# A change to a kernel

A Trainium2 kernel in Tile for eight cores. Each change is traced through the code before it is run; then its result is given, and at the end why.

## The inputs

From the reference program:

~~~python
kernel_name = 'mk_seq_preln_d1_jaxref_r4_40e712'
~~~

The reference program's inputs, by name, type and shape, before any split over the cores:

~~~text
L0_attn_x: bfloat16 [8, 512, 256]
L0_attn_ln1_w: bfloat16 [256]
L0_attn_ln1_b: bfloat16 [256]
L0_attn_q_w: bfloat16 [64, 256]
L0_attn_q_b: bfloat16 [64]
L0_attn_k_w: bfloat16 [64, 256]
L0_attn_k_b: bfloat16 [64]
L0_attn_v_w: bfloat16 [256, 256]
L0_attn_v_b: bfloat16 [256]
L0_attn_o_w: bfloat16 [256, 256]
L0_attn_o_b: bfloat16 [256]
L0_attn_ln2_w: bfloat16 [256]
L0_attn_ln2_b: bfloat16 [256]
L0_attn_f1_w: bfloat16 [1024, 256]
L0_attn_f1_b: bfloat16 [1024]
L0_attn_f2_w: bfloat16 [256, 1024]
L0_attn_f2_b: bfloat16 [256]
L0_ffn_W_fc: bfloat16 [1024, 256]
L0_ffn_ln_w: bfloat16 [1024]
L0_ffn_ln_b: bfloat16 [1024]
L0_ffn_W_proj: bfloat16 [256, 1024]
~~~

## The kernel

This version passes the check below.

~~~python
from contextlib import ExitStack
import concourse.bass as bass
import concourse.tile as tile
from concourse import mybir
from concourse.libnrt import get_dma_mask_from_physical, logical_to_physical_core_id
FP = mybir.dt.float32
BF = mybir.dt.bfloat16
ACT = mybir.ActivationFunctionType
ALU = mybir.AluOpType
AX = mybir.AxisListType
PSUM = bass.MemoryType.PSUM
GROUP = [list(range(8))]
EPS = 1e-5
CORES = ("core_a", "core_b", "hbm")
def input_shard_spec():
    return {
        "L0_attn_x": (CORES, None, None),
        "L0_attn_f1_w": (CORES, None),
        "L0_attn_f1_b": (CORES,),
        "L0_attn_f2_w": (None, CORES),
        "L0_ffn_W_fc": (CORES, None),
        "L0_ffn_W_proj": (None, CORES),
        "L0_ffn_ln_w": (CORES,),
        "L0_ffn_ln_b": (CORES,),
    }
def kernel(tc, ins, outs):
    nc = tc.nc
    with (
        tc.tile_pool(name="const", bufs=1) as cp,
        tc.tile_pool(name="work", bufs=2) as wp,
        tc.tile_pool(name="ptr", bufs=2, space=PSUM) as ptr,
        tc.tile_pool(name="pmm", bufs=4, space=PSUM) as pmm,
        tc.tile_pool(name="psm", bufs=2, space=PSUM) as psm,
    ):
        body(tc, nc, ins, outs, cp, wp, ptr, pmm, psm)
class InOrder:
    def __init__(self, tc, eng):
        self.tc, self.eng, self.last = tc, eng, None
    def pin(self, ins):
        if self.last is not None:
            self.tc.add_manual_dep(
                ins.ins, self.last.ins.name,
                mybir.DependencyInfo(mybir.DependencyClass.NoSync, mybir.DependencyReason.DATA),
                reason="keep_in_program_order",
            )
        self.last = ins
        return ins
    def __getattr__(self, name):
        f = getattr(self.eng, name)
        def call(*a, **k):
            return self.pin(f(*a, **k))
        return call
def body(tc, nc, ins, outs, cp, wp, ptr, pmm, psm):
    out = outs[0]
    x = ins["L0_attn_x"]
    g = lambda n: ins["L0_attn_" + n]
    V, S, G, T, Y = (InOrder(tc, e) for e in (nc.vector, nc.scalar, nc.gpsimd, nc.tensor, nc.sync))
    plan = []
    st8 = {}
    def at(t, fn, *a):
        plan.append((t, len(plan), fn, a))
    ident = cp.tile([128, 128], BF, name="ident")
    G.memset(ident[:], 1.0)
    G.affine_select(out=ident[:], in_=ident[:], compare_op=ALU.is_equal, fill=0.0, base=0,
                    pattern=[[1, 128]], channel_multiplier=-1)
    nhalf = cp.tile([128, 4], FP, name="nhalf")
    V.memset(nhalf[:], -0.5)
    ones = cp.tile([128, 128], BF, name="ones")
    V.memset(ones[:], 1.0)
    onesf = cp.tile([128, 128], FP, name="onesf")
    V.memset(onesf[:], 1.0)
    vt = cp.tile([128, 4, 257], BF, name="vt")
    V.memset(vt[:, :, 256:257], 1.0)
    xs = cp.tile([128, 4, 256], BF, name="xs")
    xsrc = x[0, :, :].rearrange("(c p) d -> p c d", p=128)
    ow = cp.tile([128, 2, 256], BF, name="ow")
    vw = cp.tile([128, 2, 256], BF, name="vw")
    qk = cp.tile([128, 256], BF, name="qk")
    f1n = cp.tile([128, 256], BF, name="f1n")
    f2n = cp.tile([128, 2, 128], BF, name="f2n")
    fpn = cp.tile([128, 2, 256], BF, name="fpn")
    obr = cp.tile([128, 256], BF, name="obr")
    f2br = cp.tile([128, 256], BF, name="f2br")
    va = cp.tile([128, 5], BF, name="va")
    vo = cp.tile([128, 2], BF, name="vo")
    vb = cp.tile([128, 7], BF, name="vb")
    def col(t, i, v, n, eng):
        eng.dma_start(t[:, i:i + n], v[:].rearrange("(k p) -> p k", k=n))
    with nc.allow_non_contiguous_dma(reason="vector columns"):
        Y.dma_start(xs[:, 0, :], xsrc[:, 0, :])
        Y.dma_start(qk[0:64, :], g("q_w")[:, :])
        Y.dma_start(qk[64:128, :], g("k_w")[:, :])
        Y.dma_start(ow[:], g("o_w")[:, :].rearrange("(k p) d -> p k d", p=128))
        Y.dma_start(vw[:], g("v_w")[:, :].rearrange("(k p) d -> p k d", p=128))
        Y.dma_start(xs[:, 1, :], xsrc[:, 1, :])
        col(vo, 0, g("v_b"), 2, Y)
        Y.dma_start(xs[:, 2, :], xsrc[:, 2, :])
        Y.dma_start(xs[:, 3, :], xsrc[:, 3, :])
        Y.dma_start(f1n[:], g("f1_w")[:, :])
        Y.dma_start(f2n[:], g("f2_w")[:, :].rearrange("(k p) h -> p k h", p=128))
        Y.dma_start(obr[:], g("o_b")[:].unsqueeze(0).to_broadcast([128, 256]))
        col(vb, 0, g("ln2_w"), 2, Y)
        col(vb, 2, g("ln2_b"), 2, Y)
        col(vb, 4, g("f1_b"), 1, Y)
        col(vb, 5, ins["L0_ffn_ln_w"], 1, Y)
        col(vb, 6, ins["L0_ffn_ln_b"], 1, Y)
        Y.dma_start(fpn[:, 0, :], ins["L0_ffn_W_fc"][:, :])
        Y.dma_start(fpn[:, 1, :].rearrange("p (k h) -> p k h", k=2),
                    ins["L0_ffn_W_proj"][:, :].rearrange("(k p) h -> p k h", p=128))
        Y.dma_start(f2br[:], g("f2_b")[:].unsqueeze(0).to_broadcast([128, 256]))
        col(va, 0, g("ln1_w"), 2, G)
        col(va, 2, g("ln1_b"), 2, G)
        G.dma_start(va[0:64, 4:5], g("q_b")[:].unsqueeze(1))
        G.dma_start(va[64:128, 4:5], g("k_b")[:].unsqueeze(1))
    mask = cp.tile([128, 128], BF, name="mask")
    identf = cp.tile([128, 128], FP, name="identf")
    def mk_mask():
        G.affine_select(out=mask[:], in_=ones[:], compare_op=ALU.is_ge, fill=0.0, base=0,
                        pattern=[[1, 128]], channel_multiplier=-1)
    gs = cp.tile([128, 2], FP, name="gs")
    gr = cp.tile([128, 8, 2], FP, name="gr")
    m1f = cp.tile([128, 257], FP, name="m1f")
    w12f = cp.tile([128, 8, 257], FP, name="w12f")
    m2f = cp.tile([128, 260], FP, name="m2f")
    w34f = cp.tile([128, 8, 260], FP, name="w34f")
    m1, w12, m2, w34 = (t[:].bitcast(BF) for t in (m1f, w12f, m2f, w34f))
    o = [cp.tile([128, 256], BF, name=f"o{c}") for c in range(4)]
    every = [cp.tile([128, 8, 256], BF, name=f"every{c}") for c in range(4)]
    vaf = cp.tile([128, 6], FP, name="vaf")
    vbf = cp.tile([128, 7], FP, name="vbf")
    qkT = cp.tile([128, 2, 128], BF, name="qkT")
    woT = cp.tile([128, 2, 256], BF, name="woT")
    wvo = cp.tile([128, 2, 256], BF, name="wvo")
    vbo = cp.tile([1, 256], BF, name="vbo")
    def four(shape, dt, nm, n=4):
        return [cp.tile(shape, dt, name=f"{nm}{c}") for c in range(n)]
    xn = four([128, 256], BF, "xn")
    y0 = four([128, 256], BF, "y0")
    xf = four([128, 256], BF, "xf")
    y1 = four([128, 256], FP, "y1")
    res = four([128, 256], FP, "res")
    hn = four([128, 256], BF, "hn")
    x1 = four([128, 256], FP, "x1")
    x1l = four([128, 256], FP, "x1l")
    zn = four([128, 256], BF, "zn")
    xnT = four([128, 2, 128], BF, "xnT")
    hnT = four([128, 2, 256], BF, "hnT", 2)
    znT = four([128, 2, 256], BF, "znT", 2)
    phq = four([64, 128], BF, "phq")
    phk = four([64, 128], BF, "phk")
    g1 = four([128, 8, 256], BF, "g1", 2)
    g2 = four([128, 8, 256], BF, "g2", 2)
    g2s = four([128, 8, 256], BF, "g2s", 2)
    mv0 = four([128, 2], FP, "mv0")
    mv1 = four([128, 2], FP, "mv1")
    mv2 = four([128, 2], FP, "mv2")
    tt = four([128, 4], FP, "tt")
    rs = four([128, 5], FP, "rs")
    csr = cp.tile([128, 256], FP, name="csr")
    lbr = cp.tile([128, 256], FP, name="lbr")
    with ExitStack() as stack:
        def enter():
            st8["cc"] = stack.enter_context(tc.collective(
                replica_groups=GROUP, sems=7,
                shared_outs=[gr[:], w12f[:], w34f[:]] + [e[:] for e in every]))
            for one in st8["cc"].barrier_signals:
                if one.engine == mybir.EngineType.Pool:
                    tc.add_manual_dep(one, G.last.ins.name,
                                      mybir.DependencyInfo(mybir.DependencyClass.NoSync, mybir.DependencyReason.DATA),
                                      reason="keep_in_program_order")
        def bcast(i, dst, src):
            cc = st8["cc"]
            inc = cc.remote_dma_broadcast_einops(dst, src, remote_sem=cc.sems[i], repeat="R p f -> S p R f")
            G.pin(cc.last_trigger)
            cc.wait_inc(cc.sems[i], inc, acquire=[dst])
        def power(c, i):
            G.tensor_tensor(rs[c][:, i:i + 1], tt[c][:, i:i + 1], nhalf[:, 0:1], ALU.pow)
        def bn(src, nm, c):
            st = st8["bn", nm, c] = wp.tile([128, 6], FP, name="bn" + nm, bufs=4)
            V.bn_stats(st[:], src)
        def ag(mv, nm, c, i, m_=1.0, a_=EPS):
            V.bn_aggr(mv[:], st8["bn", nm, c][:])
            V.tensor_scalar(tt[c][:, i:i + 1], mv[:, 1:2], m_, a_, ALU.mult, ALU.add)
        def va_cast():
            V.tensor_copy(vaf[:, 0:5], va[:])
            V.tensor_scalar(vaf[:, 5:6], va[:, 4:5], 1.0, None, ALU.add)
        def vb_cast():
            V.tensor_copy(vbf[:], vb[:])
        def tr2(src):
            p = ptr.tile([128, 2, 128], BF, name="p", tag="tr")
            for k in range(2):
                T.transpose(p[:, k, :], src(k), ident[:])
            return p
        def wo_t(k):
            st8["wo", k] = tr2(lambda m: ow[:, m, k * 128:(k + 1) * 128])
        def wo_e(k):
            S.copy(woT[:, k, :].rearrange("p (m f) -> p m f", m=2), st8["wo", k][:])
        def qk_t():
            st8["qk"] = tr2(lambda k: qk[:, k * 128:(k + 1) * 128])
        def qk_e():
            S.copy(qkT[:], st8["qk"][:])
        def wvo_m():
            for d in range(2):
                p = st8["wvo", d] = pmm.tile([128, 256], FP, name="pw", tag="mm")
                for k in range(2):
                    T.matmul(p[:], vw[:, k, d * 128:(d + 1) * 128], woT[:, k, :], start=k == 0, stop=k == 1)
        def wvo_e():
            S.copy(wvo[:, 0, :], st8["wvo", 0][:])
            V.tensor_copy(wvo[:, 1, :], st8["wvo", 1][:])
        def vbo_m():
            pb = st8["vbo"] = psm.tile([1, 256], FP, name="pb", tag="sm")
            for k in range(2):
                T.matmul(pb[:], vo[:, k:k + 1], woT[:, k, :], start=k == 0, stop=k == 1)
        def vbo_e():
            S.copy(vbo[:], st8["vbo"][:])
        def bn0(c):
            bn(xs[:, c, :], "a", c)
        def ag0(c):
            ag(mv0[c], "a", c, 0, 1.0 + EPS, EPS * EPS)
        def ag0b(c):
            V.tensor_scalar(tt[c][:, 1:2], mv0[c][:, 1:2], EPS, None, ALU.add)
        def xn_(c):
            V.tensor_scalar(xn[c][:], xs[:, c, :], mv0[c][:, 0:1], rs[c][:, 0:1], ALU.subtract, ALU.mult)
        def nm_(c):
            V.tensor_scalar(rs[c][:, 4:5], mv0[c][:, 0:1], rs[c][:, 1:2], -1.0, ALU.mult, ALU.mult)
        def y0_(c):
            S.activation(y0[c][:], xs[:, c, :], ACT.Identity, bias=rs[c][:, 4:5], scale=rs[c][:, 1:2])
        def y0_add(c):
            G.tensor_tensor(y0[c][:], y0[c][:], obr[:], ALU.add)
        def xf_add(c):
            G.tensor_tensor(xf[c][:], xs[:, c, :], f2br[:], ALU.add)
        def xn_t(c):
            st8["xn", c] = tr2(lambda k: xn[c][:, k * 128:(k + 1) * 128])
        def xn_e(c):
            p = st8["xn", c]
            V.tensor_scalar(xnT[c][:, 0, :], p[:, 0, :], vaf[:, 0:1], vaf[:, 2:3], ALU.mult, ALU.add)
            S.activation(xnT[c][:, 1, :], p[:, 1, :], ACT.Identity, bias=vaf[:, 3:4], scale=vaf[:, 1:2])
        def qk_m(c):
            pq = st8["pq", c] = pmm.tile([128, 128], FP, name="pq", tag="mm")
            for k in range(2):
                T.matmul(pq[:], qkT[:, k, :], xnT[c][:, k, :], start=k == 0, stop=k == 1)
        def exp_(c):
            pq = st8["pq", c]
            e = st8["e", c] = wp.tile([128, 128], BF, name="e", bufs=4)
            S.activation(e[:], pq[:], ACT.Exp, bias=vaf[:, 4:5])
            z = st8["z", c] = wp.tile([128, 128], BF, name="z", bufs=4)
            S.activation(z[:], pq[:], ACT.Identity, bias=vaf[:, 5:6])
        def phi_(c):
            e, z = st8["e", c], st8["z", c]
            V.scalar_tensor_tensor(phq[c][:], e[0:64, :], 1.0, z[0:64, :], ALU.min, ALU.max)
            V.scalar_tensor_tensor(phk[c][:], e[64:128, :], 1.0, z[64:128, :], ALU.min, ALU.max)
        def v_m(c):
            p = st8["pv", c] = pmm.tile([128, 256], FP, name="pv", tag="mm")
            for k in range(2):
                T.matmul(p[:], xnT[c][:, k, :], wvo[:, k, :], start=k == 0, stop=False)
            T.matmul(p[:], ones[0:1, 0:128], vbo[:], start=False, stop=True)
        def v_e(c):
            S.copy(vt[:, c, 0:256], st8["pv", c][:])
        def sc_m(c):
            ps = st8["ps", c] = pmm.tile([128, 4, 128], FP, name="ps", tag="mm")
            for j in range(c, -1, -1):
                T.matmul(ps[:, j, :], phk[j][:], phq[c][:], start=True, stop=True)
        def sc_e(c):
            ps = st8["ps", c]
            sc = st8["sc", c] = wp.tile([128, 4, 128], BF, name="sc", bufs=4)
            V.tensor_tensor(sc[:, c, :], ps[:, c, :], mask[:], ALU.mult)
            if c:
                S.copy(sc[:, 0:c, :], ps[:, 0:c, :])
        def av_m(c):
            sc = st8["sc", c]
            pa = st8["pa", c] = pmm.tile([128, 257], FP, name="pa", tag="mm")
            for j in range(c + 1):
                T.matmul(pa[:], sc[:, j, :], vt[:, j, :], start=j == 0, stop=j == c)
        def den_(c):
            pa = st8["pa", c]
            d = st8["den", c] = wp.tile([128, 2], FP, name="den", bufs=4)
            V.tensor_scalar(d[:, 0:1], pa[:, 256:257], 1e-6, None, ALU.add)
            V.reciprocal(d[:, 1:2], d[:, 0:1])
        def y1_(c):
            V.scalar_tensor_tensor(y1[c][:], st8["pa", c][:, 0:256], st8["den", c][:, 1:2], y0[c][:], ALU.mult, ALU.add)
        def bn1(c):
            bn(y1[c][:], "b", c)
        def ag1(c):
            ag(mv1[c], "b", c, 2)
        def res_(c):
            G.tensor_tensor(res[c][:], xf[c][:], y1[c][:], ALU.add)
        def hn_(c):
            V.tensor_scalar(hn[c][:], y1[c][:], mv1[c][:, 0:1], rs[c][:, 2:3], ALU.subtract, ALU.mult)
        def hn_t(c):
            st8["hn", c] = tr2(lambda k: hn[c][:, k * 128:(k + 1) * 128])
        def hn_e(c):
            S.copy(hnT[c // 2][:, :, (c % 2) * 128:(c % 2 + 1) * 128], st8["hn", c][:])
        def f1_t():
            st8["f1"] = tr2(lambda k: f1n[:, k * 128:(k + 1) * 128])
        def f1_e():
            u = st8["f1u"] = wp.tile([128, 2, 128], BF, name="f1u")
            S.copy(u[:], st8["f1"][:])
        def f1_s():
            for k in range(2):
                V.tensor_scalar(m1[:, k * 128:(k + 1) * 128], st8["f1u"][:, k, :], vbf[:, k:k + 1], None, ALU.mult)
        def f1_b():
            pb = st8["f1b"] = psm.tile([128, 1], FP, name="pb", tag="sm")
            for k in range(2):
                T.matmul(pb[:], st8["f1u"][:, k, :], vb[:, 2 + k:3 + k], start=k == 0, stop=k == 1)
        def f1_bv():
            V.tensor_tensor(m1f[:, 256:257], st8["f1b"][:], vbf[:, 4:5], ALU.add)
        def f2_t():
            st8["f2"] = tr2(lambda m: f2n[:, m, :])
        def f2_e():
            S.copy(m1[:, 256:512].rearrange("p (m f) -> p m f", m=2), st8["f2"][:])
        def gamma_sum():
            for i in range(2):
                j = wp.tile([128, 256], BF, name="junk")
                S.activation(j[:], fpn[:, i, :], ACT.Abs, accum_out=gs[:, i:i + 1])
        def q_g():
            gt = st8["gt"] = wp.tile([128, 2], FP, name="gt")
            V.tensor_reduce(gt[:], gr[:].rearrange("p r a -> p a r"), axis=AX.X, op=ALU.add)
        def q_gm():
            gt = st8["gt"]
            pg = st8["pg"] = psm.tile([128, 2], FP, name="pg", tag="sm")
            T.matmul(pg[:], onesf[:], gt[:], start=True, stop=True)
        def q_q():
            pg = st8["pg"]
            th = wp.tile([128, 2, 2], FP, name="th")
            n = 0.5 / (1024 * 256)
            V.tensor_scalar(th[:, 0, :], pg[:], n, 0.5e-6, ALU.mult, ALU.add)
            V.tensor_scalar(th[:, 1, :], pg[:], -n, -0.5e-6, ALU.mult, ALU.add)
            a = wp.tile([128, 2, 256], BF, name="a")
            q = st8["q"] = wp.tile([128, 2, 256], BF, name="q")
            for i in range(2):
                V.tensor_scalar(a[:, i, :], fpn[:, i, :], th[:, 1, i:i + 1], None, ALU.is_lt)
                V.scalar_tensor_tensor(q[:, i, :], fpn[:, i, :], th[:, 0, i:i + 1], a[:, i, :], ALU.is_gt, ALU.subtract)
        def q_t():
            q = st8["q"]
            st8["q0"] = tr2(lambda k: q[:, 0, k * 128:(k + 1) * 128])
            st8["q1"] = tr2(lambda k: q[:, 1, k * 128:(k + 1) * 128])
        def q_e():
            S.copy(m2[:, 0:256].rearrange("p (m f) -> p m f", m=2), st8["q0"][:])
            pu = st8["pu"] = wp.tile([128, 2, 128], BF, name="pu")
            V.tensor_copy(pu[:], st8["q1"][:])
            V.tensor_scalar(m2[:, 256:512].rearrange("p (m f) -> p m f", m=2), pu[:], vbf[:, 5:6], None, ALU.mult)
        def q_c():
            pc = st8["pc"] = psm.tile([128, 2, 2], FP, name="pc", tag="sm")
            for m in range(2):
                T.matmul(pc[:, m, :], st8["pu"][:, m, :], vb[:, 5:7], start=True, stop=True)
        def q_cv():
            V.tensor_copy(m2f[:, 256:260], st8["pc"][:].rearrange("p a b -> p (a b)"))
        def identf_():
            V.tensor_copy(identf[:], ident[:])
        def rows_v():
            ct = st8["ct"] = wp.tile([128, 4], FP, name="ct")
            V.tensor_reduce(ct[:], w34f[:, :, 256:260].rearrange("p r a -> p a r"), axis=AX.X, op=ALU.add)
        def rows_m():
            ct = st8["ct"]
            pr = st8["pr"] = psm.tile([128, 2, 2, 128], FP, name="pr", tag="sm")
            for t in range(2):
                for m in range(2):
                    T.matmul(pr[:, t, m, :], ct[:, 2 * m + t:2 * m + t + 1].to_broadcast([128, 128]), identf[:],
                             start=True, stop=True)
        def rows_e():
            S.copy(csr[:], st8["pr"][:, 0, :, :].rearrange("p a b -> p (a b)"))
            S.copy(lbr[:], st8["pr"][:, 1, :, :].rearrange("p a b -> p (a b)"))
        def f1_up(h, b):
            p = st8["pf", h, b] = pmm.tile([128, 256], FP, name="pf", tag="mm")
            for k in range(2):
                T.matmul(p[:], w12[:, b, k * 128:(k + 1) * 128], hnT[h][:, k, :], start=k == 0, stop=k == 1)
        def g1_(h, b):
            S.activation(g1[h][:, b, :], st8["pf", h, b][:], ACT.Gelu, bias=w12f[:, b, 256:257])
        def f1_down(c):
            h, cs = c // 2, slice((c % 2) * 128, (c % 2 + 1) * 128)
            p = st8["pd", c] = pmm.tile([128, 256], FP, name="pf2", tag="mm")
            for b in range(8):
                T.matmul(p[:], g1[h][:, b, cs], w12[:, b, 256:512], start=b == 0, stop=b == 7)
        def x1_(c):
            V.tensor_tensor(x1[c][:], st8["pd", c][:], res[c][:], ALU.add)
        def bn2(c):
            bn(x1[c][:], "c", c)
        def ag2(c):
            ag(mv2[c], "c", c, 3)
        def zn_(c):
            V.tensor_scalar(zn[c][:], x1[c][:], mv2[c][:, 0:1], rs[c][:, 3:4], ALU.subtract, ALU.mult)
        def zn_t(c):
            st8["zn", c] = tr2(lambda k: zn[c][:, k * 128:(k + 1) * 128])
        def zn_e(c):
            V.tensor_copy(znT[c // 2][:, :, (c % 2) * 128:(c % 2 + 1) * 128], st8["zn", c][:])
        def lb_add(c):
            G.tensor_tensor(x1l[c][:], x1[c][:], lbr[:], ALU.add)
        def f2_up(h, b):
            p = st8["pg2", h, b] = pmm.tile([128, 2, 256], FP, name="pg2", tag="mm")
            for bb in range(2):
                for k in range(2):
                    T.matmul(p[:, bb, :], w34[:, b + bb, k * 128:(k + 1) * 128], znT[h][:, k, :], start=k == 0, stop=k == 1)
        def g2_(h, b):
            S.activation(g2[h][:, b:b + 2, :], st8["pg2", h, b][:], ACT.Gelu)
        def sq(h, b):
            V.tensor_tensor(g2s[h][:, b:b + 2, :], g2[h][:, b:b + 2, :], g2[h][:, b:b + 2, :], ALU.mult)
        def f2_down(c):
            h, cs = c // 2, slice((c % 2) * 128, (c % 2 + 1) * 128)
            psq = st8["psq", c] = psm.tile([128, 2], FP, name="psq", tag="sm")
            for b in range(8):
                T.matmul(psq[:, 0:1], g2[h][:, b, cs], ones[:, 0:1], start=b == 0, stop=b == 7)
            for b in range(8):
                T.matmul(psq[:, 1:2], g2s[h][:, b, cs], ones[:, 0:1], start=b == 0, stop=b == 7)
            p = st8["pp", c] = pmm.tile([128, 256], FP, name="pp", tag="mm")
            for b in range(8):
                T.matmul(p[:], g2[h][:, b, cs], w34[:, b, 256:512], start=b == 0, stop=b == 7)
        def var_(c):
            psq = st8["psq", c]
            q2 = st8["q2", c] = wp.tile([128, 4], FP, name="q2", bufs=4)
            V.tensor_scalar(q2[:, 3:4], psq[:, 0:1], -1.0 / 1024, None, ALU.mult)
            V.tensor_tensor(q2[:, 0:1], q2[:, 3:4], q2[:, 3:4], ALU.mult)
            V.scalar_tensor_tensor(q2[:, 1:2], psq[:, 1:2], 1.0 / 1024, q2[:, 0:1], ALU.mult, ALU.subtract)
            V.tensor_scalar(q2[:, 2:3], q2[:, 1:2], 0.0, EPS, ALU.max, ALU.add)
        def vp_(c):
            q2 = st8["q2", c]
            rr = st8["rr", c] = wp.tile([128, 2], FP, name="rr", bufs=4)
            if c < 2:
                G.tensor_tensor(rr[:, 0:1], q2[:, 2:3], nhalf[:, 0:1], ALU.pow)
            else:
                S.activation(rr[:, 1:2], q2[:, 2:3], ACT.Ln)
                S.activation(rr[:, 0:1], rr[:, 1:2], ACT.Exp, scale=-0.5)
        def o_(c):
            t = wp.tile([128, 256], FP, name="t")
            V.scalar_tensor_tensor(t[:], csr[:], st8["q2", c][:, 3:4], st8["pp", c][:], ALU.mult, ALU.add)
            V.scalar_tensor_tensor(o[c][:], t[:], st8["rr", c][:, 0:1], x1l[c][:], ALU.mult, ALU.add)
        def ln_load():
            S.preload_act_table_set("natural_log_exp_and_others")
        def gelu_load():
            S.preload_act_table_set("gelu_and_others")
        def tail():
            cc = st8["cc"]
            for arm in tc.SwitchCoreId([mybir.EngineType.Pool, mybir.EngineType.SP], n=128):
                rank = arm.logical % 8
                if rank:
                    to = logical_to_physical_core_id(arm.logical - rank)
                    mask_ = get_dma_mask_from_physical(int(arm), to)
                    for c in range(4):
                        cc.remote_dma(every[c][:, rank, :], o[c][:], remote_sem=cc.sems[3 + c], pid=to % 8,
                                      routing_id=arm.pa.rid, dma_engine_mask=mask_)
                else:
                    inc = 0
                    for r in range(1, 8):
                        frm = logical_to_physical_core_id(arm.logical + r)
                        inc += get_dma_mask_from_physical(frm, int(arm)).bit_count()
                    for c in range(4):
                        rows_ = slice(c * 128, (c + 1) * 128)
                        cc.wait_inc(cc.sems[3 + c], inc, acquire=[every[c][:]])
                        nc.sync.dma_start(out[0, rows_, :], o[c][:])
                        nc.sync.dma_start(out[1:8, rows_, :].rearrange("r p d -> p r d"), every[c][:, 1:8, :])
        at(3.6, wo_t, 0)
        at(3.65, wo_t, 1)
        at(3.9, wo_e, 0)
        at(3.9, wo_e, 1)
        at(3.95, wvo_m)
        at(3.0, va_cast)
        at(3.3, qk_t)
        at(3.6, qk_e)
        at(4.0, vbo_m)
        at(4.25, wvo_e)
        at(4.3, vbo_e)
        at(2.9, mk_mask)
        LAG = 1.2
        for c in range(4):
            u = LAG * c
            at(2.2 + u, bn0, c)
            at(2.5 + u, ag0, c)
            at(2.8 + u, ag0b, c)
            at(2.8 + u, power, c, 0)
            at(3.4 + u, power, c, 1)
            at(3.4 + u, xn_, c)
            at(3.8 + u, xn_t, c)
            at(4.2 + u, xn_e, c)
            at(4.6 + u, qk_m, c)
            at(4.8 + u, v_m, c)
            at(4.95 + u, exp_, c)
            at(5.3 + u, v_e, c)
            at(5.35 + u, phi_, c)
            at(5.38 + u, nm_, c)
            at(5.4 + u, y0_, c)
            at(5.7 + u, y0_add, c)
            at(5.75 + u, sc_m, c)
            at(6.0 + u, sc_e, c)
            at(6.4 + u, av_m, c)
            at(6.8 + u, den_, c)
            at(7.0 + u, y1_, c)
            at(7.4 + u, bn1, c)
            at(7.7 + u, ag1, c)
            at(7.5 + u, xf_add, c)
            at(8.0 + u, power, c, 2)
            at(8.1 + u, res_, c)
            at(8.6 + u, hn_, c)
            at(9.0 + u, hn_t, c)
            at(9.3 + u, hn_e, c)
        at(5.6, f1_t)
        at(5.65, f2_t)
        at(5.9, f1_e)
        at(6.1, f2_e)
        at(6.2, vb_cast)
        at(6.3, f1_s)
        at(6.4, f1_b)
        at(6.45, f1_bv)
        at(6.7, bcast, 1, w12f[:], m1f[:])
        at(6.9, gamma_sum)
        at(7.8, bcast, 0, gr[:], gs[:])
        at(12.0, q_g)
        at(12.2, q_gm)
        at(12.4, q_q)
        at(13.6, q_t)
        at(13.9, q_e)
        at(14.3, q_c)
        at(14.4, q_cv)
        at(14.8, bcast, 2, w34f[:], m2f[:])
        for b in range(8):
            for h in range(2):
                at(11.0 + 0.35 * b + 3 * h, f1_up, h, b)
                at(11.3 + 0.35 * b + 3 * h, g1_, h, b)
        for c in range(4):
            u = (c % 2) * 1.1 + (c // 2) * 2.6
            at(16.8 + u, f1_down, c)
            at(17.9 + u, x1_, c)
            at(18.2 + u, bn2, c)
            at(18.5 + u, ag2, c)
            at(18.7 + u, power, c, 3)
            at(19.3 + u, zn_, c)
            at(19.8 + u, zn_t, c)
            at(20.1 + u, zn_e, c)
        at(15.0, identf_)
        at(19.8, rows_v)
        at(19.85, rows_m)
        at(20.2, rows_e)
        for c in range(4):
            at(21.0 + c, lb_add, c)
        for h in range(2):
            for b in range(0, 8, 2):
                at(21.5 + 0.3 * b + 2.6 * h, f2_up, h, b)
                at(21.8 + 0.3 * b + 2.6 * h, g2_, h, b)
                at(22.0 + 0.3 * b + 2.6 * h, sq, h, b)
        for c in range(4):
            u = 1.5 * c
            at(27.0 + u, f2_down, c)
            at(28.0 + u, var_, c)
            at(28.1 + u, vp_, c)
            at(28.2 + u, o_, c)
        at(30.5, ln_load)
        at(10.0, gelu_load)
        at(99.0, tail)
        at(4.0, enter)
        for _, _, fn, a in sorted(plan, key=lambda e: e[:2]):
            fn(*a)
~~~

## The check

Each version is built for the chip and then run in the instruction-level simulator with its race detector on. The run must end, and the outputs must be finite and agree with the reference within bounds. A version can fail by a data race, a semaphore race, a deadlock, NaN or inf, wrong values, a read of memory that it has not written, or a refusal by the build. The simulator fills memory that was never written with NaN and refuses most reads of bytes that still belong to an earlier tile. Tile gives a tile its slot at its first write; tiles of one tag take their slots in the order in which the code first writes them, while other ready work may be reordered; a deadlock over slots is found when the kernel is built.

## Change 1, to the kernel above

~~~diff
--- before.py
+++ after.py
@@ -12,6 +12,28 @@
 GROUP = [list(range(8))]
 EPS = 1e-5
 CORES = ("core_a", "core_b", "hbm")
+AFTER = {"gelu_load": "exp_.3", "ln_load": "g2_.1.0", "enter": "power.0.0"}
+ORDER = """
+identf_ bn0.0 ag0.0 mk_mask ag0b.0 va_cast power.0.0 qk_t qk_e power.0.1 xn_.0 wo_t.1 wo_t.0 wo_e.1 nm_.0
+bn0.1 wo_e.0 xn_t.0 y0_.0 ag0.1 wvo_m bn0.2 xn_e.0 power.1.0 wvo_e ag0.2 vbo_m ag0b.1 xn_.1 power.2.0
+f1_t qk_m.0 vbo_e ag0b.2 power.1.1 bn0.3 f1_e xn_t.1 xn_.2 exp_.0 v_m.0 y0_add.0 ag0.3 xn_e.1 power.3.0
+phi_.0 xn_t.2 v_e.0 nm_.1 qk_m.1 power.2.1 xn_e.2 sc_m.0 xn_.3 v_m.1 exp_.1 vb_cast ag0b.3 sc_e.0 f1_s
+power.3.1 gamma_sum av_m.0 nm_.2 phi_.1 xf_add.0 qk_m.2 xn_t.3 den_.0 y0_.1 sc_m.1 nm_.3 bcast.0 xf_add.2
+y1_.0 f2_t xn_e.3 f1_b sc_e.1 f1_bv y0_add.1 v_e.1 exp_.2 bn1.0 av_m.1 xf_add.1 q_g ag1.0 y0_.3 v_m.3
+den_.1 power.0.2 y0_.2 phi_.2 qk_m.3 y1_.1 y0_add.3 v_e.3 v_m.2 exp_.3 hn_.0 y0_add.2 bn1.1 f2_e sc_m.2
+phi_.3 v_e.2 hn_t.0 bcast.1 q_gm sc_e.2 res_.1 ag1.1 hn_e.0 sc_m.3 q_q res_.0 av_m.2 sc_e.3 power.1.2 q_t
+xf_add.3 q_e den_.2 av_m.3 hn_.1 y1_.2 hn_t.1 res_.2 q_c hn_e.1 den_.3 bn1.2 f1_up.0.4 q_cv y1_.3
+f1_up.0.5 bcast.2 g1_.0.4 ag1.2 f1_up.0.3 res_.3 bn1.3 g1_.0.5 f1_up.0.2 ag1.3 g1_.0.3 power.2.2
+f1_up.0.0 g1_.0.2 power.3.2 f1_up.0.7 hn_.2 f1_up.0.1 g1_.0.0 g1_.0.7 hn_.3 hn_t.2 f1_up.0.6 g1_.0.1
+hn_t.3 hn_e.2 f1_down.1 g1_.0.6 hn_e.3 f1_up.1.6 rows_v f1_up.1.3 x1_.1 f1_up.1.2 g1_.1.6 f1_down.0 bn2.1
+g1_.1.3 g1_.1.2 ag2.1 power.1.3 f1_up.1.0 f1_up.1.1 x1_.0 f1_up.1.4 g1_.1.0 rows_m zn_.1 g1_.1.1 bn2.0
+g1_.1.4 ag2.0 rows_e zn_t.1 f1_up.1.5 power.0.3 f1_up.1.7 zn_e.1 g1_.1.5 f1_down.3 lb_add.1 g1_.1.7 zn_.0
+lb_add.0 zn_t.0 f1_down.2 x1_.3 zn_e.0 bn2.3 lb_add.3 f2_up.0.4 ag2.3 x1_.2 f2_up.0.0 power.3.3 g2_.0.4
+bn2.2 lb_add.2 f2_up.0.2 ag2.2 g2_.0.0 sq.0.4 f2_up.0.6 power.2.3 g2_.0.2 zn_.3 sq.0.0 g2_.0.6 zn_t.3
+zn_.2 sq.0.2 zn_t.2 sq.0.6 f2_down.0 zn_e.2 zn_e.3 var_.0 f2_up.1.6 vp_.0 o_.0 f2_up.1.4 g2_.1.6
+f2_up.1.2 g2_.1.4 sq.1.6 f2_up.1.0 g2_.1.2 sq.1.4 f2_down.1 g2_.1.0 var_.1 sq.1.2 f2_down.3 vp_.1 sq.1.0
+o_.1 var_.3 f2_down.2 var_.2 vp_.3 o_.3 vp_.2 o_.2
+""".split()
 def input_shard_spec():
     return {
         "L0_attn_x": (CORES, None, None),
@@ -545,5 +567,10 @@
         at(10.0, gelu_load)
         at(99.0, tail)
         at(4.0, enter)
-        for _, _, fn, a in sorted(plan, key=lambda e: e[:2]):
+        rank_of = {n: i for i, n in enumerate(ORDER)}
+        def turn(e):
+            key = ".".join([e[2].__name__] + [str(v) for v in e[3] if isinstance(v, int)])
+            after = AFTER.get(key)
+            return rank_of[after] + 0.5 if after else rank_of.get(key, e[0] + 1e4)
+        for _, _, fn, a in sorted(plan, key=turn):
             fn(*a)
~~~

### Trace

1. The diff in order.
   - Hunk 1 adds `AFTER` (three insertion points) and `ORDER` (a list of stage keys). No buffer, shape or tag changes.
   - Hunk 2 replaces `sorted(plan, key=lambda e: e[:2])` by `key=turn`. The key is the function name plus its integer arguments. This reorders every planned stage, so it touches every tile through its program position: tags `tr` (2 slots), `mm` (4), `sm` (2), the buffers `m1f`, `m2f`, `g1`, `g2`, `g2s`, and the collective semaphores by index.

2. Do the keys resolve? `at(6.7, bcast, 1, w12f[:], m1f[:])` gives `bcast.1`, because only integers enter the key. `f1_up` with (0, 4) gives `f1_up.0.4`. `gelu_load`, `ln_load` and `enter` go through `AFTER`. `tail` has no rank and gets 99 + 10000, so it stays last. The key resolution is sound.

3. What does position mean? Each engine wrapper pins its instructions to call order, and Tile finds a read-after-write from writes already traced. A stage called before the stage that writes its input gets no wait for that write. Every producer must therefore precede its consumer in `ORDER`.

4. First stretch. `ident` is written before the plan, so `identf_` can run first. `bn0.0 ag0.0 ... ag0b.0 ... power.0.0 ... power.0.1 xn_.0` keeps the producers of `tt[0]` and `rs[0]` first. `enter` follows `power.0.0`, ahead of `bcast.0`, so `st8["cc"]` exists. For `wvo_m`, both `wo_e.1` and `wo_e.0` come earlier. `vbo_e` precedes `v_m.0`, and `va_cast` precedes `xn_e.0`.

5. Slots of `tr`. The order is `qk_t qk_e`, `wo_t.1 wo_t.0 wo_e.1 wo_e.0`, `xn_t.0`, `xn_e.0`, `f1_t`, `f1_e`, `xn_t.1`. Each third tile finds an evacuation already called. In the middle, `q_t` takes two tiles at once; `hn_e.0` and `f2_e` are both called before it. No cycle appears there.

6. Slots of `mm`. At `sc_m.1` the live tiles are pv1, pa0, pq2 and ps1, exactly four. Then `y1_.0` frees pa0, `sc_e.1` frees ps1, `v_e.1` frees pv1 and `exp_.2` frees pq2, all before `av_m.1`. In the first FFN run the live count stays at three or less. This tag is not blocked in these stretches.

7. Broadcast sources. `bcast.0` follows `gamma_sum`. `bcast.1` follows `f1_s`, `f1_bv` and `f2_e`, so all 257 columns of `m1f` are written. `bcast.2` follows `q_e` and `q_cv`, so all 260 columns of `m2f` are written. The swap of 0 and 1 keeps separate `cc.sems[i]`. `q_g` follows `bcast.0`, and `f1_up.0.4` follows `bcast.1`, `hn_e.0` and `hn_e.1`.

8. Attention reads. `av_m.2` reads `vt` blocks 0 to 2, with `v_e.2` called earlier. `av_m.3` needs `v_e.3`, also earlier. `y1_.2` needs `y0_add.2`, earlier, and `res_.3` needs `xf_add.3`, earlier. The permuted 3-before-2 order holds.

9. The first FFN down projection. `f1_down(c)` takes h = c // 2 and loops `for b in range(8)` over `T.matmul(p[:], g1[h][:, b, cs], ...)`. For c = 1, h = 0 and `cs` is 128:256, so all eight blocks of `g1[0]` are read. Their writers are `g1_.0.b`. In list order these are g1_.0.4, g1_.0.5, g1_.0.3, g1_.0.2, g1_.0.0, g1_.0.7 and g1_.0.1: seven. The next list line is `hn_t.3 hn_e.2 f1_down.1 g1_.0.6 hn_e.3`. Does any other line write block 6 first? `g1 = four([128, 8, 256], BF, "g1", 2)` has no memset, and `S.activation(g1[h][:, b, :], ...)` is the only writer. So `f1_down.1` is called while `g1[0][:, 6, :]` has never been written.

10. Could the machine reach the right result by timing? At trip b = 6 the matmul reads `g1[0][:, 6, 128:256]`. No earlier traced write covers those bytes, so no wait is attached for the activation. The later `g1_.0.6` becomes a write after that read and must wait for it. The activation therefore lands after the matmul on every schedule. It cannot be repaired by chance, and `const` has bufs=1 with one tile per name, so no older valid data lies there.

11. Is it a deadlock instead? `f1_down.1` needs `w12`, the seven written blocks and one `mm` slot. Only pf06 is live beside it. `g1_.0.6` waits on the tensor engine, which waits on nothing of block 6. The instructions proceed, so the read takes place.

12. Remaining places. `f1_down.3` is called before `g1_.1.7` (`g1_.1.5 f1_down.3 lb_add.1 g1_.1.7`), so `g1[1]` block 7 is read unwritten too. `f2_down.3` precedes `sq.1.0`, so `g2s[1]` blocks 0 and 1 are read unwritten by the `psq[:, 1:2]` matmuls. `f2_down.0` follows all four `sq.0.*` and is whole. The fault occurs three times.

13. Table loads. `gelu_load` sits after `exp_.3`, the last Exp before the Gelus. `ln_load` sits after `g2_.1.0`, the last Gelu in the list. Neither precedes the fault as a failure.

14. Weighing. The read of `g1[0]` block 6 by `f1_down.1` is certain on every schedule and is met before the other two. The bytes were never written and hold the NaN fill, so NaN in `x1[1]` would be its consequence. The first event is the read of unwritten memory. The forecast is a failure by an uninitialised read, with NaN as the nearby alternative label.

Verdict before the run: it reads memory that it has not written, or goes out of bounds (chance of passing: 3 in 100).

### Result

The version read memory that it had not written, or went out of bounds.

~~~text
concourse.bass_interp.WorkerFailure: Worker process crashed during simulation: 2 (exit code 1), 7 (exit code 1)
Worker 2 raised RuntimeError: Attempt to read data for sbuf tensor g10_230 (id: 97) accessed memory that's uninitialized
(The other workers' errors are in this exception's `raised`, and on stderr.)
~~~

## Trying a fix

Step 9 found this fault: `g10_230` is the tile named `g10`, so `g1[0]`, read by `f1_down.1` ahead of `g1_.0.6`. Step 12's two like slips, `f1_down.3` and `f2_down.3`, need the same repair: each consumer must follow its last writer in `ORDER`.

~~~diff
--- before.py
+++ after.py
@@ -26,11 +26,11 @@
 f1_up.0.5 bcast.2 g1_.0.4 ag1.2 f1_up.0.3 res_.3 bn1.3 g1_.0.5 f1_up.0.2 ag1.3 g1_.0.3 power.2.2
 f1_up.0.0 g1_.0.2 power.3.2 f1_up.0.7 hn_.2 f1_up.0.1 g1_.0.0 g1_.0.7 hn_.3 hn_t.2 f1_up.0.6 g1_.0.1
-hn_t.3 hn_e.2 f1_down.1 g1_.0.6 hn_e.3 f1_up.1.6 rows_v f1_up.1.3 x1_.1 f1_up.1.2 g1_.1.6 f1_down.0 bn2.1
+hn_t.3 hn_e.2 g1_.0.6 f1_down.1 hn_e.3 f1_up.1.6 rows_v f1_up.1.3 x1_.1 f1_up.1.2 g1_.1.6 f1_down.0 bn2.1
 g1_.1.3 g1_.1.2 ag2.1 power.1.3 f1_up.1.0 f1_up.1.1 x1_.0 f1_up.1.4 g1_.1.0 rows_m zn_.1 g1_.1.1 bn2.0
-g1_.1.4 ag2.0 rows_e zn_t.1 f1_up.1.5 power.0.3 f1_up.1.7 zn_e.1 g1_.1.5 f1_down.3 lb_add.1 g1_.1.7 zn_.0
+g1_.1.4 ag2.0 rows_e zn_t.1 f1_up.1.5 power.0.3 f1_up.1.7 zn_e.1 g1_.1.5 lb_add.1 g1_.1.7 f1_down.3 zn_.0
 lb_add.0 zn_t.0 f1_down.2 x1_.3 zn_e.0 bn2.3 lb_add.3 f2_up.0.4 ag2.3 x1_.2 f2_up.0.0 power.3.3 g2_.0.4
 bn2.2 lb_add.2 f2_up.0.2 ag2.2 g2_.0.0 sq.0.4 f2_up.0.6 power.2.3 g2_.0.2 zn_.3 sq.0.0 g2_.0.6 zn_t.3
 zn_.2 sq.0.2 zn_t.2 sq.0.6 f2_down.0 zn_e.2 zn_e.3 var_.0 f2_up.1.6 vp_.0 o_.0 f2_up.1.4 g2_.1.6
-f2_up.1.2 g2_.1.4 sq.1.6 f2_up.1.0 g2_.1.2 sq.1.4 f2_down.1 g2_.1.0 var_.1 sq.1.2 f2_down.3 vp_.1 sq.1.0
+f2_up.1.2 g2_.1.4 sq.1.6 f2_up.1.0 g2_.1.2 sq.1.4 f2_down.1 g2_.1.0 var_.1 sq.1.2 vp_.1 sq.1.0 f2_down.3
 o_.1 var_.3 f2_down.2 var_.2 vp_.3 o_.3 vp_.2 o_.2
 """.split()
~~~

All eight blocks of `g1[0]`, `g1[1]` and `g2s[1]` now have a traced writer before each down projection, so the matmuls wait for them. The first writes within the tags `mm` and `sm` keep their sequence, and each eviction called earlier only frees slots sooner. No other consumer in `ORDER` was found ahead of its producer. The remaining risk is a slot or collective fault that the early stop hid; it looks small. Chance of passing: 90 in 100.

The patched version passed the check.

The run confirms the three moves together; none was tested alone, and the patched version was not run on a chip. The patch cures the fault: each matmul read now follows a traced write of its block. It keeps the rest of the new `ORDER`: each moved stage passes only stages of other engines, so every engine keeps its call order. The printed code shows no other place to mend.

## Why change 1 failed

The deciding rule, that a read waits only for writes traced before it, comes from how Tile tracks accesses. Before the change the plan times protected these lines: `g1_` with h = 0, b = 6 stood at 13.4 and `f1_down` with c = 1 at 17.9. On a chip, not run, the matmul would consume whatever bytes were left in SBUF.

The trace in hindsight. Step 9 decided it, by running the eight trips of `f1_down.1` against seven earlier `g1_.0.b` calls; step 10 closed the hope that timing could help.

The message confirms the tensor and the uninitialised read, but names no block or instruction. Step 12's further reads, block 7 of `g1[1]` and blocks 0 and 1 of `g2s[1]`, were not reached by the reported error. The patched version has neither: `f1_down.3` now follows `g1_.1.7`, and `f2_down.3` follows `sq.1.0`.

To carry over. When a hand-written call order replaces a time-sorted plan, check for each read that the writers of all its bytes are called earlier; for a stage that loops over blocks, that means every block it reads. An order that suits stages reading single blocks may fail for a stage that reads all eight.
